# Graph attention and convolution layers over 25,000 edges of 100,000 nodes

A Trainium2 kernel in raw Bass, and a series of changes to it. Each change is traced through the code, then its result is given.

The kernel runs as phases, and inside a phase each engine has its own instruction queue, which the grouped phases build by `pipeline`. With 196 tiles of 128 edges taken four at a time there are 49 groups, and in slot t of a queue each part of lag L handles group t - L, in the order of the list. Groups pass between engines through SBUF rings indexed by `g.ring(2)` or `g.ring(4)` and through fixed 2 KiB PSUM banks. A `wait_ge` on a semaphore orders a reader behind its writer, and a `need` on an earlier count keeps a writer behind the last reader of the slot or bank that it reuses. The attention phase forms logits, a running softmax sum and a normalised residual; the edge phases B to F gather rows, multiply by weights, normalise or rectify, and send rows out.

## The inputs

The reference program's inputs, by name, type and shape:

~~~text
x: float32 [100000, 64]
src: int32 [25000]
dst: int32 [25000]
edge_attr_32: float32 [25000, 32]
L0_gnn_W_msg_w: float32 [64, 160]
L0_gnn_W_msg_b: float32 [64]
L0_gnn_W_w: float32 [128, 160]
L0_gnn_W_b: float32 [128]
L0_gnn_a: float32 [128, 1]
L1_gnn_fc_w: float32 [64, 64]
L1_gnn_fc_b: float32 [64]
L2_gnn_W1: float32 [64, 64]
L2_gnn_b1: float32 [64]
L2_gnn_W2: float32 [64, 64]
L2_gnn_b2: float32 [64]
L3_gnn_W1: float32 [64, 64]
L3_gnn_b1: float32 [64]
L3_gnn_W2: float32 [64, 64]
L3_gnn_b2: float32 [64]
~~~

## The kernel

This version passes the check below. Parts that the changes do not touch are left out, as marked.

~~~python
from contextlib import ExitStack
import concourse.bass as bass
from concourse import mybir
from concourse.alu_op_type import AluOpType as ALU
F32 = mybir.dt.float32
F16 = mybir.dt.float16
I32 = mybir.dt.int32
ACT = mybir.ActivationFunctionType
P = 128
N = 100000
E = 25000
F = 64
EF = 32
TILES = -(-E // P)
EPAD = TILES * P
GT = 4
GROUPS = TILES // GT
W = GT * P
UR = 2 * W
NODE_UNITS = -(-N // UR)
EDGE_UNITS = -(-EPAD // UR)
HALF = TILES // 2
LO = 512
HI = TILES
EPS = 1e-5
FAR = 1e30
ZERO_ROW = EPAD
UNROLL = 4
class Step:
    def __init__(self, h, off):
        self.h, self.off = h, off
    def at(self, c=0):
        return self.h * UNROLL + (self.off + c)
    def back(self, lag):
        return Step(self.h, self.off - lag)
    def ring(self, r):
        return self.off % r
    def turn(self, r):
        return self.h * (UNROLL // r) + self.off // r
def need(eng, sem, value, cap=None):
    if isinstance(value, int):
        if value <= 0:
            return
        if cap is not None:
            value = min(value, cap)
    eng.wait_ge(sem, value)
def pool_need(eng, s, sem, value):
# ... lines 48 to 50 left out
    eng.sem_inc(s["passed"], 1)
def pipeline(eng, n, parts):
    most = max(lag for lag, _ in parts)
    def slot(h, off, check):
        for lag, fn in parts:
            if not check or 0 <= off - lag < n:
                fn(Step(h, off - lag))
    head = -(-(most + UNROLL + 1) // UNROLL) * UNROLL
    tail = n // UNROLL * UNROLL
    for t in range(head):
        slot(0, t, True)
    with eng.Fori(head // UNROLL, tail // UNROLL) as h:
        for j in range(UNROLL):
            slot(h, j, False)
    for t in range(tail, n + most):
        slot(0, t, True)
def build(nc, A, out):
    with ExitStack() as top:
        def sb(name, shape, dt=F32, ctx=top):
            return ctx.enter_context(nc.sbuf_tensor(name, shape, dt))
        def dram(name, shape, dt=F32):
            return nc.dram_tensor(name, shape, dt).ap()
        bank = [top.enter_context(nc.psum_tensor(f"bank{i}", [P, 512], F32)) for i in range(8)]
        C = dict(
            ident=sb("ident", [P, P]), center=sb("center", [P, P]), mean=sb("mean", [P, P]),
            eps=sb("eps", [P, 1]), wconv=sb("wconv", [P, 4, P]), bias=sb("bias", [P, 8]),
            fc=sb("fc", [F + 1, F]), wm_se=sb("wm_se", [96, F]), wm_d=sb("wm_d", [F, F]),
            v_se=sb("v_se", [96, P]), v_d=sb("v_d", [F, P]), c0=sb("c0", [P, 1]),
            take_sum=sb("take_sum", [P, F]),
            src=sb("src_i", [P, TILES], I32), dst=sb("dst_i", [P, TILES], I32),
            scat=sb("scat_i", [P, TILES], I32), slot=sb("slot_i", [P, TILES], I32),
            slotf=sb("slot_f", [P, TILES]), oscale=sb("oscale", [P, TILES]))
        D = dict(
            xs=dram("xs_rows", (EPAD, F)), xd=dram("xd_rows", (EPAD, F)),
            table=dram("node_table", (HI * LO, 2)),
# ... lines 86 to 94 left out
        K = dict(nc=nc, A=A, out=out, bank=bank, C=C, D=D, sb=sb)
# ... lines 96 to 117 left out
def one(name, ctx, nc):
    sem = nc.alloc_semaphore(name)
# ... lines 120 to 133 left out
def index_phase(K, outer):
    nc, A, C, D, bank = K["nc"], K["A"], K["C"], K["D"], K["bank"]
    H = dict(
# ... lines 137 to 140 left out
    with Phase(nc) as ctx:
        def sb(name, shape, dt=F32):
            return ctx.enter_context(nc.sbuf_tensor(name, shape, dt))
# ... lines 144 to 166 left out
        with nc.Block() as block:
            NW = 9 + 8 + 10
            @block.vector
            def _(v):
                n = [0]
                def link(ins):
                    n[0] += 1
                    ins.then_inc(s["v"], 1)
                    v.wait_ge(s["v"], n[0])
                v.memset(ed[:, 0:2, :], N)
                v.memset(ed[:, 2:4, :], -1)
                v.memset(C["wconv"][:, :, :], 0.0)
                v.memset(zrow[:, :], 0.0).then_inc(s["cleared"], 1)
                link(v.memset(C["eps"][:, :], EPS))
                link(v.memset(ones[:, :], 1.0))
                link(v.memset(C["center"][:, :], 0.0))
                link(v.memset(C["mean"][:, :], 0.0))
                link(v.memset(C["take_sum"][:, :], 0.0))
                for i in range(2):
                    link(v.memset(C["center"][i * F:i * F + F, i * F:i * F + F], -1.0 / F))
                    link(v.memset(C["mean"][i * F:i * F + F, i * F:i * F + F], 1.0 / F))
                link(v.memset(C["take_sum"][96:P, :], 1.0 / 32))
                v.wait_ge(s["pool"], 5)
                link(v.tensor_tensor(C["center"][:, :], C["center"][:, :], C["ident"][:, :], ALU.add))
                link(v.tensor_copy(H["io"][:, :], io[:, :]))
                link(v.tensor_copy(tnf[:, :], tn[:, :]))
                link(v.tensor_copy(pnf[:, :], pn[:, :]))
                v.wait_ge(s["weights"], NW * 16)
                link(v.tensor_scalar(a_rep[:, :], ones[:, 0:P], a_col[:, 0:1], None, ALU.mult))
                mark["a"] = n[0]
# ... lines 197 to 233 left out
                    link(v.tensor_copy(lo[:, :], hl[:, 1, :]))
                    link(v.tensor_scalar(clipped[:, :], tf[:, i, :], float(N - 1), None, ALU.min))
                link(v.tensor_copy(C["scat"][:, :], tf[:, 2, :]))
                link(v.tensor_tensor(H["w1"][:, :], tf[:, 3, :], tnf[:, :], ALU.mult))
                link(v.tensor_scalar(H["w2"][:, :], tf[:, 3, :], pnf[:, 0:1], None, ALU.mult))
                v.wait_ge(s["pe"], 4)
                link(v.tensor_copy(C["wm_se"][:, :], bank[6][0:96, 0:F]))
                link(v.tensor_copy(C["wm_d"][:, :], bank[6][0:F, 64:128]))
                link(v.tensor_copy(C["fc"][0:F, :], bank[6][0:F, 128:192]))
                link(v.tensor_copy(C["v_se"][:, :], bank[6][0:96, 256:384]))
                link(v.tensor_copy(C["v_d"][:, :], bank[6][0:F, 384:512]))
                link(v.tensor_copy(C["c0"][:, :], bank[7][:, 0:1]))
            @block.gpsimd
            def _(g):
                g.memset(C["ident"][:, :], 0.0).then_inc(s["pool"], 1)
                g.wait_ge(s["pool"], 1)
                g.affine_select(out=C["ident"][:, :], in_=C["ident"][:, :], compare_op=ALU.not_equal, fill=1.0,
                                base=0, pattern=[[-1, P]], channel_multiplier=1).then_inc(s["pool"], 1)
                g.iota(io[:, :], pattern=[[1, LO]], base=0, channel_multiplier=0).then_inc(s["pool"], 1)
                g.iota(tn[:, :], pattern=[[P, TILES]], base=P, channel_multiplier=0).then_inc(s["pool"], 1)
                g.iota(pn[:, :], pattern=[[0, 1]], base=0, channel_multiplier=1).then_inc(s["pool"], 1)
            @block.sync
            def _(sp):
                def load(dst_ap, src_ap, sem=s["weights"]):
                    sp.dma_start(dst_ap, src_ap).then_inc(sem, 16)
                sp.wait_ge(s["cleared"], 1)
# ... lines 260 to 290 left out
                for row, i in ((D["same"], 0), (D["f2"], 6), (sets[0][:, 1, :], 0), (sets[0][:, 2, :], 5),
                               (sets[1][:, 1, :], 0), (sets[1][:, 2, :], 6)):
                    load(row.rearrange("o (p c) -> (o p) c", c=256), q[:, i, :], s["rows"])
                sp.wait_ge(s["rows"], 12 * 16)
            @block.tensor
            def _(pe):
                pe.wait_ge(s["v"], mark["scan"])
                pe.matmul(bank[0][0:1, 0:HALF], q[:, 4, 255:256], C["ident"][0:HALF, 0:HALF], start=True, stop=True)
                pe.matmul(bank[0][0:1, 128:128 + HALF], q[:, 3, 255:256], C["ident"][0:HALF, 0:HALF],
                          start=True, stop=True).then_inc(s["pe"], 1)
                pe.wait_ge(s["v"], mark["carry"])
                pe.matmul(bank[1][0:HALF, 0:1], carry[0:1, 0:HALF], ones[0:1, 0:1],
                          start=True, stop=True).then_inc(s["pe"], 1)
                for i, a in enumerate((ef[:, 0, :], ef[:, 1, :], q[:, 2, :], q[:, 1, :])):
                    for j in range(2):
                        last = pe.transpose(bank[2 + i][:, 128 * j:128 * j + HALF], a[:, 128 * j:128 * j + P],
                                            C["ident"][0:HALF, 0:HALF])
                last.then_inc(s["pe"], 1)
                pe.wait_ge(s["v"], mark["a"])
                pe.wait_ge(s["weights"], NW * 16)
                pe.transpose(bank[6][0:96, 0:F], wm[:, 0:96], C["ident"][0:F, 0:F])
                pe.transpose(bank[6][0:F, 64:128], wm[:, 96:160], C["ident"][0:F, 0:F])
                pe.transpose(bank[6][0:F, 128:192], fcw[:, :], C["ident"][0:F, 0:F])
                pe.matmul(bank[6][0:96, 256:384], ww[:, 0:96], a_rep[:, :], start=True, stop=True)
                pe.matmul(bank[6][0:F, 384:512], ww[:, 96:160], a_rep[:, :], start=True, stop=True)
                pe.matmul(bank[7][:, 0:1], a_rep[:, :], wb[:, :], start=True, stop=True).then_inc(s["pe"], 1)
            @block.scalar
            def _(act):
                act.wait_ge(s["v"], mark["count"])
                act.activation(q[:, 5:7, :], q[:, 5:7, :], ACT.Sqrt).then_inc(s["evac"], 1)
    return H
def tile_rows(a, g):
    return a[bass.ds(g.at() * W, W), :].rearrange("(t p) f -> p t f", p=P)
def table_phase(K, outer, H):
    nc, A, C, D, bank = K["nc"], K["A"], K["C"], K["D"], K["bank"]
    with Phase(nc) as ctx:
        def sb(name, shape, dt=F32):
            return ctx.enter_context(nc.sbuf_tensor(name, shape, dt))
        R = 4
# ... lines 330 to 341 left out
        with nc.Block() as block:
# ... lines 343 to 359 left out
                def link(ins):
                    n[0] += 1
                    ins.then_inc(s["v"], 1)
                    v.wait_ge(s["v"], n[0])
# ... lines 364 to 373 left out
            def _(act):
                act.wait_ge(s["v"], 2)
                act.activation(deg[:, :, :], deg[:, :, :], ACT.Sqrt).then_inc(s["rooted"], 1)
            @block.tensor
            def _(pe):
                def count(g):
                    k = g.ring(R)
                    first = isinstance(g.at(), int) and g.at() == 0
                    final = isinstance(g.at(), int) and g.at() == TILES - 1
                    pe.wait_ge(s["hot"], g.at(1))
                    for m in range(2):
                        part = slice(m * HALF, m * HALF + HALF)
                        pe.matmul(bank[m][0:HALF, :], s_hi[:, k, part], s_lo[:, k, :], start=first, stop=final,
                                  skip_group_check=True)
                        pe.matmul(bank[2 + m][0:HALF, :], d_h1[:, k, part], d_lo[:, k, :], start=first,
                                  stop=False, skip_group_check=True)
                        last = pe.matmul(bank[2 + m][0:HALF, :], d_h2[:, k, part], d_lo[:, k, :], start=False,
                                         stop=final, skip_group_check=True)
                    last.then_inc(s["counted"], 1)
                pipeline(pe, TILES, [(0, count)])
            @block.gpsimd
            def _(g):
                gather(s, g, K["A"]["x"], N, C["src"], ring, idx_ring, GT, F, s["kept"], 16)
            @block.sync
            def _(sp):
                def keep(g):
                    k = g.ring(2)
                    sp.wait_ge(s["gathered"][k], g.turn(2) * (16 * GT) + 16 * GT)
                    sp.dma_start(tile_rows(D["xs"], g), ring[:, k, :].rearrange("p (t f) -> p t f", f=F)) \
                        .then_inc(s["kept"][k], 16)
                pipeline(sp, GROUPS, [(0, keep)])
                for k in range(2):
                    sp.wait_ge(s["kept"][k], (GROUPS - k + 1) // 2 * 16)
                sp.wait_ge(s["v"], 8)
                sp.dma_start(D["table"].rearrange("(m p l) c -> p m l c", m=2, p=HALF), tab[:, :, :, :]) \
                    .then_inc(s["stored"], 16)
                sp.wait_ge(s["stored"], 16)
CENTER_LAG = {1: 1, 2: 2, 3: 4}
NORM_LAG = {1: 2, 2: 3, 3: 5}
CONV_LAG = {2: 4, 3: 6}
OUT_LAG = 7
def unit_phase(K, kind):
# ... lines 416 to 420 left out
    with Phase(nc) as ctx:
        def sb(name, r, shape=W, dt=F32):
            return ctx.enter_context(nc.sbuf_tensor(f"{kind}_{name}", [P, r, shape], dt))
# ... lines 424 to 454 left out
        with nc.Block() as block:
# ... lines 456 to 496 left out
                def _(g):
                    gather(s, g, A["x"], N, C["dst"], fetch_ring, idx_ring, 2, F, s["kept"], 16)
                    look_up(K, s, g, tab_ring, idx_ring)
            @block.tensor
            def _(pe):
                def turn(g):
                    pe.wait_ge(s["loaded"][g.ring(4)], g.turn(4) * 16 + 16)
                    need(pe, s["xT"], g.at(), n)
                    for j in range(GT):
                        last = pe.transpose(bank[0][:, j * P:j * P + P], x_in[:, g.ring(4), j * P:j * P + P],
                                            C["ident"][:, :])
                    last.then_inc(s["turned"], 1)
                def center(i, src, ready, r):
                    def part(g):
                        pe.wait_ge(ready, g.at(1))
                        need(pe, s["h"][i], g.at())
                        pe.matmul(bank[i][:, :], C["center"][:, :], src[:, g.ring(r), :], start=True, stop=True) \
                            .then_inc(s["centered"][i], 1)
                    return CENTER_LAG[i], part
                def variance(i):
                    def part(g):
                        pe.wait_ge(s["squared"][i], g.at(1))
                        for j in norms:
                            need(pe, s["std"][j], g.at(NORM_LAG[i] - NORM_LAG[j] + (1 if j < i else 0)), n)
                        pe.matmul(bank[4][:, :], C["mean"][:, :], square[:, i - 1, :], start=True, stop=True) \
                            .then_inc(s["var"][i], 1)
                    return NORM_LAG[i], part
# ... lines 524 to 540 left out
                def turn_back(g):
                    pe.wait_ge(s["x4"], g.at(1))
                    need(pe, s["out_rows"], g.at())
                    for j in range(GT):
                        last = pe.transpose(bank[7][:, j * P:j * P + P], x4[:, g.ring(2), j * P:j * P + P],
                                            C["ident"][:, :])
                    last.then_inc(s["outT"], 1)
# ... lines 548 to 609 left out
            def _(v):
# ... lines 611 to 657 left out
                pipeline(v, n, parts)
def gather(s, eng, table, rows, idx, ring, idx_ring, per, width, reader, count):
    def fetch(g):
        k = g.ring(2)
        pool_need(eng, s, reader[k], g.turn(2) * count)
        eng.tensor_copy(idx_ring[:, k, 0:per], idx[:, bass.ds(g.at() * per, per)]).then_inc(s["indexed"], 1)
        pool_need(eng, s, s["indexed"], g.at(1))
        for j in range(per):
            eng.indirect_dma_start(
                out=ring[:, k, j * width:(j + 1) * width], out_offset=None, in_=table,
                in_offset=bass.IndirectOffsetOnAxis(ap=idx_ring[:, k, j:j + 1], axis=0),
                bounds_check=rows - 1, oob_is_err=False).then_inc(s["gathered"][k], 16)
    pipeline(eng, TILES // per, [(0, fetch)])
    for k in range(2):
        eng.wait_ge(s["gathered"][k], (TILES // per - k + 1) // 2 * 16 * per)
def look_up(K, s, eng, ring, idx_ring):
    C = K["C"]
    def fetch(g):
        k = g.ring(2)
        pool_need(eng, s, s["copied"], g.at(-1) * 2)
# ... lines 678 to 692 left out
def mask_phase(K):
    nc, C, D, bank = K["nc"], K["C"], K["D"], K["bank"]
    with Phase(nc) as ctx:
        loc = ctx.enter_context(nc.sbuf_tensor("loc", [P, 2, TILES], F32))
        turned = ctx.enter_context(nc.sbuf_tensor("mask_rows", [HALF, 3, 2, P], F32))
# ... lines 698 to 700 left out
            def _(v):
                v.tensor_copy(C["slot"][:, :], C["slotf"][:, :])
                v.tensor_scalar(loc[:, 0, :], C["slotf"][:, :], float(ZERO_ROW), None, ALU.is_equal).then_inc(s["made"], 1)
                v.wait_ge(s["made"], 1)
                v.tensor_tensor(loc[:, 1, :], loc[:, 0, :], C["oscale"][:, :], ALU.mult).then_inc(s["made"], 1)
                v.wait_ge(s["turned"], 1)
                for i in range(3):
                    last = v.tensor_copy(turned[:, i, :, :].rearrange("p j c -> p (j c)"), bank[i][0:HALF, 0:2 * P])
                last.then_inc(s["copied"], 1)
            @block.tensor
            def _(pe):
                pe.wait_ge(s["made"], 2)
                for i, a in enumerate((loc[:, 0, :], loc[:, 1, :], C["oscale"][:, :])):
                    for j in range(2):
                        last = pe.transpose(bank[i][0:HALF, j * P:j * P + P], a[:, j * HALF:(j + 1) * HALF],
                                            C["ident"][:, :])
                last.then_inc(s["turned"], 1)
            @block.sync
            def _(sp):
                sp.wait_ge(s["copied"], 1)
                for i, row in enumerate((D["row_sets"][1][:, 0, :], D["row_sets"][0][:, 0, :], D["osc"])):
                    sp.dma_start(row.rearrange("o (j t c) -> (o t) j c", j=2, t=HALF), turned[:, i, :, :]) \
                        .then_inc(s["stored"], 16)
                sp.wait_ge(s["stored"], 48)
def pair_cols(pairs, g):
    return pairs[bass.ds(g.at() * (GT // 2), GT // 2), :, :].rearrange("q (h f) n -> f (q h) n", h=2)
def cols(a, g):
    return a[:, bass.ds(g.at() * W, W)]
def spread(row, g, partitions):
    return row[:, bass.ds(g.at() * W, W)].broadcast_to([partitions, W])
def attention_phase(K):
    nc, A, C, D, bank = K["nc"], K["A"], K["C"], K["D"], K["bank"]
    n = GROUPS
    with Phase(nc) as ctx:
        def sb(name, p, r, w=W):
            return ctx.enter_context(nc.sbuf_tensor(f"at_{name}", [p, r, w], F32))
# ... lines 737 to 749 left out
        with nc.Block() as block:
            @block.sync
            def _(sp):
# ... lines 753 to 779 left out
                def keep(g):
                    k = g.ring(2)
                    sp.wait_ge(s["res"], g.at(1))
                    sp.dma_start(cols(D["res"][0], g), res[:, k, :]).then_inc(s["res_stored"][k], 16)
                def keep_rows(g):
                    k = g.ring(2)
                    sp.wait_ge(s["rows"], g.at(1))
                    sp.dma_start(tile_rows(D["rows"][0], g), rows[:, k, :].rearrange("p (t f) -> p t f", f=F)) \
                        .then_inc(s["rows_stored"][k], 16)
# ... lines 789 to 793 left out
            def loaded(g):
                return g.turn(4) * 64 + (80 if isinstance(g.at(), int) and g.at() == n - 1 else 64)
            @block.gpsimd
            def _(g):
                g.memset(edge_in[:, :, :], 1.0).then_inc(s["filled"], 1)
            @block.tensor
            def _(pe):
                def turn_edges(g):
                    k = g.ring(4)
                    pe.wait_ge(s["loaded"][k], loaded(g))
                    need(pe, s["edge_copied"], g.at())
                    pe.sem_inc(s["pe_passed"], 1)
                    for t in range(GT):
                        last = pe.matmul(bank[0][64:P, t * P:t * P + P], edge_in[:, k, t * 64:t * 64 + 64],
                                         C["ident"][:, :], start=True, stop=True)
                    last.then_inc(s["edge_turned"], 1)
                def logits(g):
                    k = g.ring(4)
                    pe.wait_ge(s["edge_copied"], g.at(1))
                    need(pe, s["z"], g.at())
                    pe.sem_inc(s["pe_passed"], 1)
                    pe.matmul(bank[1][:, :], C["v_se"][:, :], feat[0:96, k, :], start=True, stop=False)
                    pe.matmul(bank[1][:, :], C["v_d"][:, :], hd[:, k, :], start=False, stop=True).then_inc(s["logits"], 1)
                def mix(g):
                    k = g.ring(2)
                    pe.wait_ge(s["total"], g.at(1))
                    need(pe, s["agg"], g.at())
                    pe.sem_inc(s["pe_passed"], 1)
                    pe.matmul(bank[2][0:F, :], C["wm_se"][:, :], total[0:96, k, :], start=True, stop=True)
                    pe.matmul(bank[3][0:F, :], C["take_sum"][:, :], total[:, k, :], start=True, stop=True)
                    pe.matmul(bank[4][0:F, :], C["wm_d"][:, :], hd[:, g.ring(4), :], start=True, stop=True) \
                        .then_inc(s["mixed"], 1)
                def center(g):
                    pe.wait_ge(s["x1"], g.at(1))
                    need(pe, s["h1"], g.at())
                    pe.sem_inc(s["pe_passed"], 1)
                    pe.matmul(bank[5][0:F, :], C["center"][0:F, 0:F], x1[:, g.ring(4), :], start=True, stop=True) \
                        .then_inc(s["centered"], 1)
                def variance(g):
                    pe.wait_ge(s["squared"], g.at(1))
                    need(pe, s["std"], g.at())
                    pe.sem_inc(s["pe_passed"], 1)
                    pe.matmul(bank[6][0:F, :], C["mean"][0:F, 0:F], square[:, g.ring(2), :], start=True, stop=True) \
                        .then_inc(s["var"], 1)
                def turn(g):
                    pe.wait_ge(s["h1"], g.at(1))
                    need(pe, s["rows"], g.at())
                    pe.sem_inc(s["pe_passed"], 1)
                    for t in range(GT):
                        last = pe.transpose(bank[7][:, t * F:t * F + F], h1[:, g.ring(2), t * P:t * P + P],
                                            C["ident"][0:F, 0:F])
                    last.then_inc(s["turned"], 1)
                pipeline(pe, n, [(3, mix), (5, variance), (1, logits), (6, turn), (0, turn_edges), (4, center)])
            @block.scalar
            def _(act):
                act.preload_act_table_set("natural_log_exp_and_others")
                def copy_edges(g):
                    act.wait_ge(s["edge_turned"], g.at(1))
                    need(act, s["part"], g.at(-3), n)
                    need(act, s["logits"], g.at(-3), n)
                    act.activation(feat[F:P, g.ring(4), :], bank[0][F:P, :], ACT.Copy).then_inc(s["edge_copied"], 1)
                def bias_logits(g):
                    act.wait_ge(s["logits"], g.at(1))
                    need(act, s["logit"], g.at(-1), n)
                    act.activation(z[:, g.ring(2), :], bank[1][:, :], ACT.Identity, bias=C["c0"][:, 0:1]) \
                        .then_inc(s["z"], 1)
                def weights(g):
                    k = g.ring(2)
                    act.wait_ge(s["dd"], g.at(1))
                    need(act, s["total"], g.at(-1), n)
                    act.activation(decay[:, k, :], da[:, k, :], ACT.Exp).then_inc(s["decay"], 1)
                    act.wait_ge(s["db"], g.at(1))
                    need(act, s["part"], g.at(-1), n)
                    act.activation(weight[:, k, :], db[:, k, :], ACT.Exp).then_inc(s["weight"], 1)
                def invert_sum(g):
                    k = g.ring(2)
                    act.wait_ge(s["mixed"], g.at(1))
                    act.activation(lnsum[:, k, :], bank[3][0:F, :], ACT.Ln).then_inc(s["lnsum"], 1)
                    act.wait_ge(s["lnsum"], g.at(1))
                    need(act, s["scaled"], g.at(-1), n)
                    act.activation(inv[:, k, :], lnsum[:, k, :], ACT.Exp, scale=-1.0).then_inc(s["inv"], 1)
                def relu_agg(g):
                    k = g.ring(2)
                    act.wait_ge(s["agg"], g.at(1))
                    need(act, s["x1"], g.at(-1), n)
                    act.activation(relu[:, k, :], agg[:, k, :], ACT.Relu, bias=C["bias"][0:F, 4:5]).then_inc(s["relu"], 1)
                def squares(g):
                    act.wait_ge(s["centered"], g.at(1))
                    need(act, s["var"], g.at(-1), n)
                    act.activation(square[:, g.ring(2), :], bank[5][0:F, :], ACT.Square).then_inc(s["squared"], 1)
                def deviation(g):
                    k = g.ring(2)
                    act.wait_ge(s["var"], g.at(1))
                    act.activation(std[:, k, :], bank[6][0:F, :], ACT.Ln, bias=C["eps"][0:F, 0:1]).then_inc(s["std"], 1)
                    act.wait_ge(s["std"], g.at(1))
                    need(act, s["h1"], g.at(-1), n)
                    act.activation(rstd[:, k, :], std[:, k, :], ACT.Exp, scale=-0.5).then_inc(s["rstd"], 1)
                def copy_rows(g):
                    act.wait_ge(s["turned"], g.at(1))
                    need(act, s["rows_stored"][g.ring(2)], g.turn(2) * 16)
                    act.activation(rows[:, g.ring(2), :], bank[7][:, 0:GT * F], ACT.Copy).then_inc(s["rows"], 1)
                pipeline(act, n, [(3, invert_sum), (5, deviation), (1, bias_logits), (3, relu_agg), (6, copy_rows),
                                  (0, copy_edges), (4, squares), (1, weights)])
            @block.vector
            def _(v):
                def residual(g):
                    k = g.ring(2)
                    v.wait_ge(s["relu"], g.at(1))
                    v.wait_ge(s["loaded_x"][g.ring(4)], g.turn(4) * 16 + 16)
                    need(v, s["centered"], g.at(-1), n)
                    need(v, s["res"], g.at(-1), n)
                    v.tensor_tensor(x1[:, g.ring(4), :], xd[:, g.ring(4), :], relu[:, k, :], ALU.add).then_inc(s["x1"], 1)
                def sum_runs(g):
                    k = g.ring(2)
                    v.wait_ge(s["weight"], g.at(1))
                    need(v, s["total"], g.at(-1), n)
                    v.tensor_tensor(part[:, k, :], feat[:, g.ring(4), :], weight[:, k, :], ALU.mult) \
                        .then_inc(s["part"], 1)
                    v.wait_ge(s["part"], g.at(1))
                    v.wait_ge(s["decay"], g.at(1))
                    need(v, s["mixed"], g.at(-1), n)
                    need(v, s["total"], g.at())
                    first = isinstance(g.at(), int) and g.at() == 0
                    v.tensor_tensor_scan(total[:, k, :], decay[:, k, :], part[:, k, :],
                                         0.0 if first else total[:, 1 - k, W - 1:W], ALU.mult, ALU.add) \
                        .then_inc(s["total"], 1)
                def maxima(g):
                    k = g.ring(2)
                    first = isinstance(g.at(), int) and g.at() == 0
# ... lines 923 to 942 left out
                    need(v, s["decay"], g.at(-1), n)
                    v.tensor_tensor(da[:, k, :], seam[:, k, :], peak[:, k, 0:W], ALU.add).then_inc(s["da"], 1)
                    v.wait_ge(s["da"], g.at(1))
                    v.tensor_tensor(da[:, k, :], da[:, k, :], peak[:, k, 1:W + 1], ALU.subtract).then_inc(s["dd"], 1)
                def divide(g):
                    k = g.ring(2)
                    v.wait_ge(s["inv"], g.at(1))
# ... lines 950 to 952 left out
                    need(v, s["relu"], g.at(-1), n)
                    v.tensor_tensor(agg[:, k, :], bank[4][0:F, :], scaled[:, k, :], ALU.add).then_inc(s["agg"], 1)
                def normalise(g):
                    k = g.ring(2)
                    v.wait_ge(s["rstd"], g.at(1))
                    need(v, s["turned"], g.at(-1), n)
                    need(v, s["res"], g.at(-1), n)
                    v.scalar_tensor_tensor(h1[:, k, :], bank[5][0:F, :], 0.0, rstd[:, k, :], ALU.max, ALU.mult) \
                        .then_inc(s["h1"], 1)
                    v.wait_ge(s["h1"], g.at(1))
                    need(v, s["res_stored"][k], g.turn(2) * 16)
                    v.tensor_tensor(res[:, k, :], x1[:, g.ring(4), :], h1[:, k, :], ALU.add).then_inc(s["res"], 1)
                def seams(g):
                    k = g.ring(2)
                    v.wait_ge(s["loaded"][g.ring(4)], loaded(g))
                    need(v, s["dd"], g.at(-1), n)
                    v.tensor_scalar(seam[:, k, :], same[:, g.ring(4), :], FAR, -FAR, ALU.mult, ALU.add).then_inc(s["seam"], 1)
                pipeline(v, n, [(4, residual), (2, sum_runs), (3, divide), (5, normalise), (1, maxima), (0, seams)])
def edge_phase(K, stage):
    nc, A, C, D, bank = K["nc"], K["A"], K["C"], K["D"], K["bank"]
    n = GROUPS
    i = "BCDEF".index(stage)
    first, mid, norm, last = stage == "B", stage in "CE", stage in "BD", stage == "F"
    KR = F + 1 if first else F
    weight = C["fc"][:, :] if first else C["wconv"][0:F, i - 1, 0:F]
    bias = None if first else C["bias"][0:F, i - 1:i]
    with Phase(nc) as ctx:
        def sb(name, p, r, w=W, dt=F32):
            return ctx.enter_context(nc.sbuf_tensor(f"{stage}_{name}", [p, r, w], dt))
# ... lines 982 to 984 left out
        sets = ctx.enter_context(nc.sbuf_tensor(f"{stage}_sets", [KR, 4, 3, W], F32))
# ... lines 986 to 989 left out
        SCALE = 4 if norm else 3
        TURN_BACK = SCALE + 1 if not last else 3
# ... lines 992 to 996 left out
        NL = 2 + 1 + norm + 2 * last
# ... lines 998 to 1008 left out
        with nc.Block() as block:
            @block.sync
            def _(sp):
# ... lines 1012 to 1042 left out
                def keep_x(g):
                    k = g.ring(4)
                    sp.wait_ge(s["x"], g.at(1))
                    sp.dma_start(cols(D["res"][2], g), x[:, k, :]).then_inc(s["kept_x"][k], 16)
                def keep_rows(g):
                    k = g.ring(2)
                    sp.wait_ge(s["rows"], g.at(1))
                    sp.dma_start(tile_rows(D["rows"][i + 1], g), rows[:, k, :].rearrange("p (t f) -> p t f", f=F)) \
                        .then_inc(s["rows_stored"][k], 16)
# ... lines 1052 to 1061 left out
            def loaded(g):
                return g.turn(4) * (16 * NL) + 16 * NL
            @block.gpsimd
            def _(gp):
                def fetch(g):
                    k = g.ring(2)
                    pool_need(gp, s, s["gs"] if first else s["turned"], g.at(-1))
                    gp.tensor_copy(idx_ring[:, k, :], C["slot"][:, bass.ds(g.at() * GT, GT)]).then_inc(s["indexed"], 1)
                    pool_need(gp, s, s["indexed"], g.at(1))
                    for j in range(GT):
                        gp.indirect_dma_start(
                            out=ring[:, k, j * F:(j + 1) * F], out_offset=None, in_=D["rows"][i],
                            in_offset=bass.IndirectOffsetOnAxis(ap=idx_ring[:, k, j:j + 1], axis=0),
                            bounds_check=EPAD, oob_is_err=False).then_inc(s["gathered"][k], 16)
                def send(g):
                    k = g.ring(2)
                    pool_need(gp, s, s["sent"][k], g.turn(2) * (16 * GT))
                    gp.tensor_copy(sent_idx[:, k, :], C["scat"][:, bass.ds(g.at() * GT, GT)]).then_inc(s["sent_indexed"], 1)
                    pool_need(gp, s, s["sent_indexed"], g.at(1))
                    pool_need(gp, s, s["rows"], g.at(1))
                    for j in range(GT):
                        gp.indirect_dma_start(
                            out=K["out"], out_offset=bass.IndirectOffsetOnAxis(ap=sent_idx[:, k, j:j + 1], axis=0),
                            in_=rows[:, k, j * F:(j + 1) * F], in_offset=None,
                            bounds_check=N - 1, oob_is_err=False).then_inc(s["sent"][k], 16)
                pipeline(gp, n, [(0, fetch)] + ([(TURN_BACK + 1, send)] if last else []))
                if last:
                    for k in range(2):
                        gp.wait_ge(s["sent"][k], (n - k + 1) // 2 * 16 * GT)
            @block.tensor
            def _(pe):
                def turn(g):
                    k = g.ring(2)
                    if first:
                        pe.wait_ge(s["gs"], g.at(1))
                    else:
                        pe.wait_ge(s["gathered"][k], g.turn(2) * (16 * GT) + 16 * GT)
                    need(pe, s["part"], g.at(-1), n)
                    pe.sem_inc(s["pe_passed"], 1)
                    for t in range(GT):
                        fin = pe.transpose(bank[k][0:F, t * P:t * P + P], src_turned[:, k, t * F:t * F + F],
                                           C["ident"][:, :])
                    fin.then_inc(s["turned"], 1)
                def product(g):
                    k = g.ring(2)
                    pe.wait_ge(s["total"] if first else s["full"], g.at(1))
                    need(pe, s["scaled"], g.at(-1), n)
                    pe.sem_inc(s["pe_passed"], 1)
                    pe.matmul(bank[2 + k][0:F, :], weight, (total if first else full)[:, k, :],
                              start=True, stop=True).then_inc(s["product"], 1)
                def center(g):
                    pe.wait_ge(s["x"], g.at(1))
                    need(pe, s["h"], g.at(-1), n)
                    pe.sem_inc(s["pe_passed"], 1)
                    pe.matmul(bank[4 + 3 * g.ring(2)][0:F, :], C["center"][0:F, 0:F], x[:, g.ring(4), :], start=True, stop=True) \
                        .then_inc(s["centered"], 1)
                def variance(g):
                    pe.wait_ge(s["squared"], g.at(1))
                    need(pe, s["std"], g.at())
                    pe.sem_inc(s["pe_passed"], 1)
                    pe.matmul(bank[5][0:F, :], C["mean"][0:F, 0:F], square[:, g.ring(2), :], start=True, stop=True) \
                        .then_inc(s["var"], 1)
                def turn_back(g):
                    pe.wait_ge(made_last, g.at(1))
                    need(pe, s["rows"], g.at())
                    pe.sem_inc(s["pe_passed"], 1)
                    for t in range(GT):
                        fin = pe.transpose(bank[6][:, t * F:t * F + F],
                                           hs_buf[:, g.ring(4 if last else 2), t * P:t * P + P], C["ident"][0:F, 0:F])
                    fin.then_inc(s["turned_back"], 1)
                parts = [(1, turn), (2, product)] + ([(4, variance)] if norm else []) + [(TURN_BACK, turn_back)]
                pipeline(pe, n, parts + ([(3, center)] if norm else []))
            @block.scalar
            def _(act):
                act.preload_act_table_set("natural_log_exp_and_others")
                def relu(g):
                    k = g.ring(2)
                    act.wait_ge(s["scaled"], g.at(1))
                    need(act, s["hs"], g.at(-1), n)
                    act.activation(h[:, k, :], scaled[:, k, :], ACT.Relu, bias=bias).then_inc(s["h"], 1)
                def squares(g):
                    act.wait_ge(s["centered"], g.at(1))
                    need(act, s["var"], g.at(-1), n)
                    act.activation(square[:, g.ring(2), :], bank[4 + 3 * g.ring(2)][0:F, :], ACT.Square).then_inc(s["squared"], 1)
                def deviation(g):
                    k = g.ring(2)
                    act.wait_ge(s["var"], g.at(1))
                    act.activation(std[:, k, :], bank[5][0:F, :], ACT.Ln, bias=C["eps"][0:F, 0:1]).then_inc(s["std"], 1)
                    act.wait_ge(s["std"], g.at(1))
                    need(act, s["h"], g.at(-1), n)
                    act.activation(rstd[:, k, :], std[:, k, :], ACT.Exp, scale=-0.5).then_inc(s["rstd"], 1)
                def copy_rows(g):
                    k = g.ring(2)
                    act.wait_ge(s["turned_back"], g.at(1))
                    if last:
                        need(act, s["sent"][k], g.turn(2) * (16 * GT))
                    else:
                        need(act, s["rows_stored"][k], g.turn(2) * 16)
                    act.activation(rows[:, k, :], bank[6][:, 0:GT * F], ACT.Copy).then_inc(s["rows"], 1)
                parts = ([(2, relu)] if mid else []) + ([(4, deviation)] if norm else [])
                pipeline(act, n, parts + [(TURN_BACK, copy_rows)] + ([(3, squares)] if norm else []))
            @block.vector
            def _(v):
                def finish(g):
                    k = g.ring(2)
                    v.wait_ge(s["product"], g.at(1))
                    need(v, s["h"] if mid else (s["y"] if last else s["x"]), g.at(-1), n)
                    v.tensor_tensor(scaled[:, k, :], bank[2 + k][0:F, :], factor[:, g.ring(4), :], ALU.mult) \
# ... lines 1170 to 1178 left out
                    if first:
                        v.tensor_tensor(x[:, g.ring(4), :], scaled[:, k, :], base[:, g.ring(4), :], ALU.add).then_inc(s["x"], 1)
                    elif norm:
                        v.scalar_tensor_tensor(x[:, g.ring(4), :], scaled[:, k, :], bias, base[:, g.ring(4), :],
                                               ALU.add, ALU.add).then_inc(s["x"], 1)
                    else:
                        need(v, s["x"], g.at(-1), n)
                        v.scalar_tensor_tensor(y[:, k, :], scaled[:, k, :], bias, h3in[:, g.ring(4), :],
                                               ALU.add, ALU.add).then_inc(s["y"], 1)
                        v.wait_ge(s["y"], g.at(1))
                        v.scalar_tensor_tensor(x[:, g.ring(4), :], y[:, k, :], 0.0, base[:, g.ring(4), :],
                                               ALU.max, ALU.add).then_inc(s["x"], 1)
                def sum_runs(g):
                    k = g.ring(2)
                    start = isinstance(g.at(), int) and g.at() == 0
# ... lines 1194 to 1201 left out
                    v.tensor_tensor_scan(total[:, k, :], same[:, g.ring(4), :], part[:, g.ring(4), :],
                                         0.0 if start else total[:, 1 - k, W - 1:W], ALU.mult, ALU.add) \
                        .then_inc(s["total"], 1)
                    if not first:
                        v.wait_ge(s["total"], g.at(1))
                        need(v, s["product"], g.at(-1), n)
                        v.tensor_tensor(full[:, k, :], total[:, k, :], before[:, g.ring(4), :], ALU.add) \
                            .then_inc(s["full"], 1)
                def normalise(g):
                    k = g.ring(2)
                    v.wait_ge(s["rstd"], g.at(1))
# ... lines 1213 to 1217 left out
                    if first:
                        v.wait_ge(s["h"], g.at(1))
                        kept_free(v, g)
                        v.tensor_tensor(res[:, k, :], x[:, g.ring(4), :], h[:, k, :], ALU.add).then_inc(s["res"], 1)
                def scale(g):
                    k = g.ring(2)
# ... lines 1224 to 1226 left out
                    if norm:
                        v.wait_ge(s["loaded_late"][g.ring(4)], g.turn(4) * 16 + 16)
                    v.tensor_tensor(hs[:, k, :], h[:, k, :], (nfactor if norm else factor)[:, g.ring(4), :],
                                    ALU.mult).then_inc(s["hs"], 1)
                def give(g):
# ... lines 1232 to 1236 left out
                    if first:
                        v.wait_ge(s["gathered"][k], g.turn(2) * (16 * GT) + 16 * GT)
                        need(v, s["turned"], g.at(-1), n)
                        v.tensor_tensor(
# ... lines 1241 to 1246 left out
_INS = ["x", "src", "dst", "edge_attr_32", "L0_gnn_W_msg_w", "L0_gnn_W_msg_b", "L0_gnn_W_w", "L0_gnn_W_b",
        "L0_gnn_a", "L1_gnn_fc_w", "L1_gnn_fc_b", "L2_gnn_W1", "L2_gnn_b1", "L2_gnn_W2", "L2_gnn_b2",
        "L3_gnn_W1", "L3_gnn_b1", "L3_gnn_W2", "L3_gnn_b2"]
def kernel(**inputs):
# ... lines 1251 to 1256 left out
    for name in _INS:
        a = _np.ascontiguousarray(inputs[name])
        arrays[f"in_{name}_dram"] = a
        args[name] = nc.dram_tensor(f"in_{name}_dram", a.shape, _mybir.dt.from_np(a.dtype),
                                    kind="ExternalInput").ap()
    out = nc.dram_tensor("out_0_dram", (N, F), F32, kind="ExternalOutput").ap()
# ... lines 1263 to 1266 left out
~~~

## The check

Each version is built for the chip and then run in the instruction-level simulator with its race detector on. The run must end, and the outputs must be finite and agree with the reference within bounds. A version can fail by a data race (a PSUM bank conflict among them), a semaphore race, a deadlock, NaN or inf, wrong values, a read of memory that it has not written, or a refusal by the build. The simulator fills memory that was never written with NaN and refuses most reads of bytes that still belong to an earlier tile.

## Change 1, to the kernel above

~~~diff
--- before.py
+++ after.py
@@ -902,7 +902,7 @@
                     v.wait_ge(s["loaded_x"][g.ring(4)], g.turn(4) * 16 + 16)
                     need(v, s["centered"], g.at(-1), n)
                     need(v, s["res"], g.at(-1), n)
-                    v.tensor_tensor(x1[:, g.ring(4), :], xd[:, g.ring(4), :], relu[:, k, :], ALU.add).then_inc(s["x1"], 1)
+                    v.tensor_tensor(x1[:, k, :], xd[:, g.ring(4), :], relu[:, k, :], ALU.add).then_inc(s["x1"], 1)
                 def sum_runs(g):
                     k = g.ring(2)
                     v.wait_ge(s["weight"], g.at(1))
@@ -961,13 +961,13 @@
                         .then_inc(s["h1"], 1)
                     v.wait_ge(s["h1"], g.at(1))
                     need(v, s["res_stored"][k], g.turn(2) * 16)
-                    v.tensor_tensor(res[:, k, :], x1[:, g.ring(4), :], h1[:, k, :], ALU.add).then_inc(s["res"], 1)
+                    v.tensor_tensor(res[:, k, :], x1[:, k, :], h1[:, k, :], ALU.add).then_inc(s["res"], 1)
                 def seams(g):
                     k = g.ring(2)
                     v.wait_ge(s["loaded"][g.ring(4)], loaded(g))
                     need(v, s["dd"], g.at(-1), n)
                     v.tensor_scalar(seam[:, k, :], same[:, g.ring(4), :], FAR, -FAR, ALU.mult, ALU.add).then_inc(s["seam"], 1)
-                pipeline(v, n, [(4, residual), (2, sum_runs), (3, divide), (5, normalise), (1, maxima), (0, seams)])
+                pipeline(v, n, [(4, residual), (2, sum_runs), (1, maxima), (3, divide), (4, normalise), (0, seams)])
 def edge_phase(K, stage):
     nc, A, C, D, bank = K["nc"], K["A"], K["C"], K["D"], K["bank"]
     n = GROUPS
~~~

The change makes residual and normalise index x1 by k, moves normalise to lag 4 in the vector pipeline, and places maxima ahead of divide. Two things are to be checked: whether center, indexing x1 with g.ring(4), reads the slot that residual wrote for that group, and whether everything behind s["rstd"] can complete while the vector engine waits in normalise at lag 4.

`residual` is the only printed writer of `x1`, and with `k = g.ring(2)` it fills slots 0 and 1 alone. `center` still multiplies `x1[:, g.ring(4), :]`. Groups 0 and 1 index the same slot both ways. Group 2 is written to slot 0 while `center` reads slot 2, and `pe.wait_ge(s["x1"], g.at(1))` counts three residuals without naming a slot.

`normalise` of group g stands in vector slot g+4. The scalar queue reaches `deviation` of g in slot g+5, behind `weights` of g+3 and `invert_sum` of g+2. Those need `maxima` of g+3, `sum_runs` of g+2 and `divide` of g+1, all issued in vector slot g+4 ahead of `normalise`. Of group g, `squares` and `variance` need `residual`, which is first in that slot, and `center` behind it; their other waits are on earlier groups. No circle closes there.

The queues therefore reach `center` of group 2. Slot 2 of `x1` has never been written, so the simulator refuses the read. On a chip, groups with remainder 2 or 3 modulo 4 would be centred from leftover bytes.

Verdict: it reads memory that it has not written, or goes out of bounds.

Result: the version read memory that it had not written, or went out of bounds.

~~~text
RuntimeError: Attempt to read data for sbuf tensor at_x1 (id: 137) accessed memory that's uninitialized
~~~

## Change 2, to the kernel above

~~~diff
--- before.py
+++ after.py
@@ -827,7 +827,7 @@
                     pe.wait_ge(s["x1"], g.at(1))
                     need(pe, s["h1"], g.at())
                     pe.sem_inc(s["pe_passed"], 1)
-                    pe.matmul(bank[5][0:F, :], C["center"][0:F, 0:F], x1[:, g.ring(4), :], start=True, stop=True) \
+                    pe.matmul(bank[5][0:F, :], C["center"][0:F, 0:F], x1[:, g.ring(2), :], start=True, stop=True) \
                         .then_inc(s["centered"], 1)
                 def variance(g):
                     pe.wait_ge(s["squared"], g.at(1))
@@ -843,7 +843,7 @@
                         last = pe.transpose(bank[7][:, t * F:t * F + F], h1[:, g.ring(2), t * P:t * P + P],
                                             C["ident"][0:F, 0:F])
                     last.then_inc(s["turned"], 1)
-                pipeline(pe, n, [(3, mix), (5, variance), (1, logits), (6, turn), (0, turn_edges), (4, center)])
+                pipeline(pe, n, [(1, logits), (3, mix), (4, center), (0, turn_edges), (5, turn), (4, variance)])
             @block.scalar
             def _(act):
                 act.preload_act_table_set("natural_log_exp_and_others")
@@ -892,8 +892,8 @@
                     act.wait_ge(s["turned"], g.at(1))
                     need(act, s["rows_stored"][g.ring(2)], g.turn(2) * 16)
                     act.activation(rows[:, g.ring(2), :], bank[7][:, 0:GT * F], ACT.Copy).then_inc(s["rows"], 1)
-                pipeline(act, n, [(3, invert_sum), (5, deviation), (1, bias_logits), (3, relu_agg), (6, copy_rows),
-                                  (0, copy_edges), (4, squares), (1, weights)])
+                pipeline(act, n, [(1, bias_logits), (3, invert_sum), (4, squares), (0, copy_edges), (1, weights),
+                                  (3, relu_agg), (4, deviation), (5, copy_rows)])
             @block.vector
             def _(v):
                 def residual(g):
~~~

The change makes the attention phase's center read x1 through g.ring(2) and gives the tensor and scalar pipelines a new order, with variance and deviation at lag 4 and turn and copy_rows at lag 5. Two things are to be checked: whether the reordered waits can all be met without a cycle between engines, and whether center reads the x1 slot that residual wrote for that group.

`normalise` of group g is in vector slot g+5 and waits for `deviation` of g, in scalar slot g+4, which waits for `variance` of g in tensor slot g+4. Ahead of that `variance` stands `turn` of g-1, which needs `normalise` of g-1 in vector slot g+4, and that needs `deviation` of g-1 from scalar slot g+3. `weights` of g+3, ahead of `deviation` of g, needs `maxima` of g+3 in vector slot g+4, behind the same `normalise` of g-1. Each dependence on a normalisation steps one slot back, so no circle closes.

`residual` writes `x1[:, g.ring(4), :]`, so group 2 goes to slot 2. `center` reads `x1[:, g.ring(2), :]`, which for group 2 is slot 0. `residual` of group 4, the next writer of slot 0, waits for `s["centered"]` at 3, so slot 0 still holds group 0.

The read is ordered and initialised, so no race arises. Every group with remainder 2 or 3 modulo 4 centres the `x1` of the group two before it; `squares` and `normalise` take `bank[5]` from that, and the outputs are wrong.

Verdict: it gives wrong values.

Result: the version gave wrong values.

~~~text
output 0 (100000, 64): relative error 1.614e-01 (under 2e-2 is asked for); farthest at (71137, 4): 10.747451782226562 for 0.29117336869239807
~~~

## Change 3, to the kernel above

~~~diff
--- before.py
+++ after.py
@@ -1084,7 +1084,7 @@
                             out=K["out"], out_offset=bass.IndirectOffsetOnAxis(ap=sent_idx[:, k, j:j + 1], axis=0),
                             in_=rows[:, k, j * F:(j + 1) * F], in_offset=None,
                             bounds_check=N - 1, oob_is_err=False).then_inc(s["sent"][k], 16)
-                pipeline(gp, n, [(0, fetch)] + ([(TURN_BACK + 1, send)] if last else []))
+                pipeline(gp, n, [(0, fetch)] + ([(5, send)] if last else []))
                 if last:
                     for k in range(2):
                         gp.wait_ge(s["sent"][k], (n - k + 1) // 2 * 16 * GT)
@@ -1111,9 +1111,9 @@
                               start=True, stop=True).then_inc(s["product"], 1)
                 def center(g):
                     pe.wait_ge(s["x"], g.at(1))
-                    need(pe, s["h"], g.at(-1), n)
+                    need(pe, s["h"], g.at())
                     pe.sem_inc(s["pe_passed"], 1)
-                    pe.matmul(bank[4 + 3 * g.ring(2)][0:F, :], C["center"][0:F, 0:F], x[:, g.ring(4), :], start=True, stop=True) \
+                    pe.matmul(bank[4][0:F, :], C["center"][0:F, 0:F], x[:, g.ring(4), :], start=True, stop=True) \
                         .then_inc(s["centered"], 1)
                 def variance(g):
                     pe.wait_ge(s["squared"], g.at(1))
@@ -1123,14 +1123,14 @@
                         .then_inc(s["var"], 1)
                 def turn_back(g):
                     pe.wait_ge(made_last, g.at(1))
-                    need(pe, s["rows"], g.at())
+                    need(pe, s["rows"], g.at(-1), n)
                     pe.sem_inc(s["pe_passed"], 1)
                     for t in range(GT):
-                        fin = pe.transpose(bank[6][:, t * F:t * F + F],
+                        fin = pe.transpose(bank[6 + g.ring(2)][:, t * F:t * F + F],
                                            hs_buf[:, g.ring(4 if last else 2), t * P:t * P + P], C["ident"][0:F, 0:F])
                     fin.then_inc(s["turned_back"], 1)
-                parts = [(1, turn), (2, product)] + ([(4, variance)] if norm else []) + [(TURN_BACK, turn_back)]
-                pipeline(pe, n, parts + ([(3, center)] if norm else []))
+                parts = [(2, product)] + ([(3, center)] if norm else []) + [(4, turn_back)]
+                pipeline(pe, n, parts + ([(3, variance)] if norm else []) + [(0, turn)])
             @block.scalar
             def _(act):
                 act.preload_act_table_set("natural_log_exp_and_others")
~~~

The change puts the edge phase's center in bank[4] alone, alternates turn_back between bank[6] and bank[7], and alters the tensor pipeline's lags and the lag of send. Two things are to be checked: whether squares and copy_rows read the banks that center and turn_back fill for the same group, and whether the new tensor order can advance against the unchanged scalar and vector pipelines.

`turn_back` now fills `bank[6 + g.ring(2)]`, while `copy_rows` still reads `bank[6][:, 0:GT * F]` for every group. Group 1 is transposed into `bank[7]`, and `copy_rows` of group 1 reads `bank[6]`. `turn_back` of group 2 writes `bank[6]` again behind `need(pe, s["rows"], g.at(-1), n)`, a count of 1, which covers `copy_rows` of group 0 only.

In stage B `TURN_BACK` is 5. Scalar slot 6 holds `deviation` of 2, `copy_rows` of 1, then `squares` of 3. Tensor slot 6 holds `product` of 4, `center` of 3, then `turn_back` of 2. `center` of 3 needs `s["h"]` at 3, so `normalise` of 2, which needs `deviation` of 2. The tensor queue can thus advance, synchronised with the scalar queue only up to the instruction before `copy_rows` of 1.

The transpose and that read meet on `bank[6]` unordered. The Trainium skill's PSUM page makes this a collision on one bank and quadrant. `squares` of group 1 also reads `bank[7]` where `center` wrote `bank[4]`; that spoils values, compared only after the run, so the race comes first.

Verdict: it fails with a data race.

Result: the version failed with a data race.

~~~text
PsumBankConflict: PSUM bank conflict (core 0): PE WRITE(bank6) and the earlier Activation READ(bank6) both use PSUM bank 6, partitions 0-31, and nothing orders them: the earlier instruction is Activation instruction #2226 and engine PE is only synchronized with Activation instructions through #2225. Two engines may not access one 2048-byte PSUM bank within the same 32-partition quadrant at the same time, reads included and whether or not their bytes overlap (here partitions 0-127 on Activation and 0-127 on PE): the bank is one single-ported RAM per partition and the hardware does not arbitrate. On trn2 the NEFF runs to completion and NRT reports TRAINIUM_NC_ERROR_TYPE_PSUM_COLLISION (NRT_EXEC_COMPLETED_WITH_ERR, code 1004), a colliding read can return corrupted data and a colliding Activation or DVE write is mostly dropped; measured for every pairing of a PE write, an Activation read or write and a DVE read or write in one block, clean across quadrants and across banks. Order the two with a semaphore wait, or put them on different banks. (neuron-cc's scheduler fences such pairs, in a pass concourse does not run; Tile serializes the accesses to each PSUM bank.)
[cut]
~~~

## Change 4, to the kernel above

~~~diff
--- before.py
+++ after.py
@@ -74,9 +74,9 @@
         C = dict(
             ident=sb("ident", [P, P]), center=sb("center", [P, P]), mean=sb("mean", [P, P]),
             eps=sb("eps", [P, 1]), wconv=sb("wconv", [P, 4, P]), bias=sb("bias", [P, 8]),
-            fc=sb("fc", [F + 1, F]), wm_se=sb("wm_se", [96, F]), wm_d=sb("wm_d", [F, F]),
+            fc=sb("fc", [F + 1, F]), wm_d=sb("wm_d", [F, F]),
             v_se=sb("v_se", [96, P]), v_d=sb("v_d", [F, P]), c0=sb("c0", [P, 1]),
-            take_sum=sb("take_sum", [P, F]),
+            wm_sum=sb("wm_sum", [P, P]),
             src=sb("src_i", [P, TILES], I32), dst=sb("dst_i", [P, TILES], I32),
             scat=sb("scat_i", [P, TILES], I32), slot=sb("slot_i", [P, TILES], I32),
             slotf=sb("slot_f", [P, TILES]), oscale=sb("oscale", [P, TILES]))
@@ -181,11 +181,11 @@
                 link(v.memset(ones[:, :], 1.0))
                 link(v.memset(C["center"][:, :], 0.0))
                 link(v.memset(C["mean"][:, :], 0.0))
-                link(v.memset(C["take_sum"][:, :], 0.0))
+                link(v.memset(C["wm_sum"][:, :], 0.0))
                 for i in range(2):
                     link(v.memset(C["center"][i * F:i * F + F, i * F:i * F + F], -1.0 / F))
                     link(v.memset(C["mean"][i * F:i * F + F, i * F:i * F + F], 1.0 / F))
-                link(v.memset(C["take_sum"][96:P, :], 1.0 / 32))
+                link(v.memset(C["wm_sum"][96:P, F:P], 1.0 / 32))
                 v.wait_ge(s["pool"], 5)
                 link(v.tensor_tensor(C["center"][:, :], C["center"][:, :], C["ident"][:, :], ALU.add))
                 link(v.tensor_copy(H["io"][:, :], io[:, :]))
@@ -237,7 +237,7 @@
                 link(v.tensor_tensor(H["w1"][:, :], tf[:, 3, :], tnf[:, :], ALU.mult))
                 link(v.tensor_scalar(H["w2"][:, :], tf[:, 3, :], pnf[:, 0:1], None, ALU.mult))
                 v.wait_ge(s["pe"], 4)
-                link(v.tensor_copy(C["wm_se"][:, :], bank[6][0:96, 0:F]))
+                link(v.tensor_copy(C["wm_sum"][0:96, 0:F], bank[6][0:96, 0:F]))
                 link(v.tensor_copy(C["wm_d"][:, :], bank[6][0:F, 64:128]))
                 link(v.tensor_copy(C["fc"][0:F, :], bank[6][0:F, 128:192]))
                 link(v.tensor_copy(C["v_se"][:, :], bank[6][0:96, 256:384]))
@@ -819,8 +819,7 @@
                     pe.wait_ge(s["total"], g.at(1))
                     need(pe, s["agg"], g.at())
                     pe.sem_inc(s["pe_passed"], 1)
-                    pe.matmul(bank[2][0:F, :], C["wm_se"][:, :], total[0:96, k, :], start=True, stop=True)
-                    pe.matmul(bank[3][0:F, :], C["take_sum"][:, :], total[:, k, :], start=True, stop=True)
+                    pe.matmul(bank[2][:, :], C["wm_sum"][:, :], total[:, k, :], start=True, stop=True)
                     pe.matmul(bank[4][0:F, :], C["wm_d"][:, :], hd[:, g.ring(4), :], start=True, stop=True) \
                         .then_inc(s["mixed"], 1)
                 def center(g):
@@ -868,7 +867,7 @@
                 def invert_sum(g):
                     k = g.ring(2)
                     act.wait_ge(s["mixed"], g.at(1))
-                    act.activation(lnsum[:, k, :], bank[3][0:F, :], ACT.Ln).then_inc(s["lnsum"], 1)
+                    act.activation(lnsum[:, k, :], bank[2][F:P, :], ACT.Ln).then_inc(s["lnsum"], 1)
                     act.wait_ge(s["lnsum"], g.at(1))
                     need(act, s["scaled"], g.at(-1), n)
                     act.activation(inv[:, k, :], lnsum[:, k, :], ACT.Exp, scale=-1.0).then_inc(s["inv"], 1)
@@ -900,8 +899,8 @@
                     k = g.ring(2)
                     v.wait_ge(s["relu"], g.at(1))
                     v.wait_ge(s["loaded_x"][g.ring(4)], g.turn(4) * 16 + 16)
-                    need(v, s["centered"], g.at(-1), n)
-                    need(v, s["res"], g.at(-1), n)
+                    need(v, s["centered"], g.at(-3), n)
+                    need(v, s["res"], g.at(-3), n)
                     v.tensor_tensor(x1[:, g.ring(4), :], xd[:, g.ring(4), :], relu[:, k, :], ALU.add).then_inc(s["x1"], 1)
                 def sum_runs(g):
                     k = g.ring(2)
@@ -1129,7 +1128,7 @@
                         fin = pe.transpose(bank[6][:, t * F:t * F + F],
                                            hs_buf[:, g.ring(4 if last else 2), t * P:t * P + P], C["ident"][0:F, 0:F])
                     fin.then_inc(s["turned_back"], 1)
-                parts = [(1, turn), (2, product)] + ([(4, variance)] if norm else []) + [(TURN_BACK, turn_back)]
+                parts = ([(1, turn), (2, product)] if mid or last else [(2, product), (1, turn)]) + ([(4, variance)] if norm else []) + [(TURN_BACK, turn_back)]
                 pipeline(pe, n, parts + ([(3, center)] if norm else []))
             @block.scalar
             def _(act):
~~~

The change merges wm_se and take_sum into wm_sum with one matmul into bank[2], loosens two waits in residual, and swaps turn and product for two edge stages. Two things are to be checked: whether both halves of bank[2] hold what the separate matmuls gave, and whether the g.at(-3) waits on s["centered"] and s["res"] cover every reader of the x1 slot being overwritten.

`wm_sum` is zeroed, then `wm_sum[96:P, F:P]` is set to 1/32 and `wm_sum[0:96, 0:F]` takes the transposed weights, each step linked on `s["v"]`. Output rows 0 to 63 of `bank[2]` get the weights times `total[0:96]` plus zero times rows 96 to 127. Rows 64 to 127 get the 1/32 sum of rows 96 to 127, which `bank[2][F:P, :]` hands to `Ln`. `s["mixed"]` rides on the later `bank[4]` matmul, and matmuls complete in program order (the Trainium skill, TensorE page). The next `mix` waits for `s["agg"]`, signalled after `divide` waited for `s["inv"]`, so the `Ln` read is over before `bank[2]` is rewritten.

`residual` of group 8 overwrites slot 0, last held by group 4. Both `g.at(-3)` waits ask for 5, the increments of groups 0 to 4. The printed readers of `x1` are `center`, which signals `s["centered"]`, and the `res` addition, which signals `s["res"]`. Both are covered exactly.

The swapped edge parts keep `turn` of g in slot g+1 and `product` of g in slot g+2. `product` of g, now ahead of `turn` of g+1, waits for the sums of group g and the scaling of group g-2, and the `turn` of both groups went out in earlier slots.

Verdict: it passes the check.

Result: the version passed the check.

## Change 5, on top of change 4

~~~diff
--- before.py
+++ after.py
@@ -891,8 +891,8 @@
                     act.wait_ge(s["turned"], g.at(1))
                     need(act, s["rows_stored"][g.ring(2)], g.turn(2) * 16)
                     act.activation(rows[:, g.ring(2), :], bank[7][:, 0:GT * F], ACT.Copy).then_inc(s["rows"], 1)
-                pipeline(act, n, [(3, invert_sum), (5, deviation), (1, bias_logits), (3, relu_agg), (6, copy_rows),
-                                  (0, copy_edges), (4, squares), (1, weights)])
+                pipeline(act, n, [(1, bias_logits), (3, invert_sum), (5, deviation), (6, copy_rows),
+                                  (0, copy_edges), (4, squares), (1, weights), (3, relu_agg)])
             @block.vector
             def _(v):
                 def residual(g):
@@ -966,7 +966,7 @@
                     v.wait_ge(s["loaded"][g.ring(4)], loaded(g))
                     need(v, s["dd"], g.at(-1), n)
                     v.tensor_scalar(seam[:, k, :], same[:, g.ring(4), :], FAR, -FAR, ALU.mult, ALU.add).then_inc(s["seam"], 1)
-                pipeline(v, n, [(4, residual), (2, sum_runs), (3, divide), (5, normalise), (1, maxima), (0, seams)])
+                pipeline(v, n, [(4, residual), (2, sum_runs), (1, maxima), (3, divide), (5, normalise), (0, seams)])
 def edge_phase(K, stage):
     nc, A, C, D, bank = K["nc"], K["A"], K["C"], K["D"], K["bank"]
     n = GROUPS
~~~

The change moves relu_agg to the end of the attention phase's scalar pipeline and places maxima ahead of divide in the vector pipeline. Two things are to be checked: whether weights, now ahead of relu_agg, can always receive s["dd"] from maxima without waiting on work queued behind it, and whether residual still receives s["relu"] for its group from a relu_agg that can already have run.

`weights` of group g is in scalar slot g+1 and waits for `maxima` of g in vector slot g+1. Ahead of that `maxima` stand `residual` of g-3, fed by `relu_agg` of g-3 in scalar slot g, and `sum_runs` of g-1, fed by `weights` of g-1 in scalar slot g. `bias_logits` of g is first in scalar slot g+1, and its `logits` stands in tensor slot g+1 behind `mix` of g-2 and `variance` of g-4, which are fed from vector slot g and scalar slot g. `maxima` also needs `s["decay"]` at g-1, which is `weights` of g-2. Nothing on this path is queued behind `weights` of g.

`relu_agg` of g closes scalar slot g+3, and `residual` of g opens vector slot g+4. `relu_agg` needs `s["agg"]` from `divide` of g in vector slot g+3, which needs `invert_sum` of g, earlier in the same scalar slot. `squares` of g-1, also ahead of it, needs `center` of g-1 and so `normalise` of g-2. That stands in vector slot g+3 and needs `deviation` of g-2, which precedes `squares` in scalar slot g+3. `weights` of g+2 needs `maxima` of g+2, ahead of `divide` in vector slot g+3.

So `relu_agg` completes without `residual` of its own group, and every wait is met.

Verdict: it passes the check.

Result: the version passed the check.

## Change 6, on top of change 5

~~~diff
--- before.py
+++ after.py
@@ -826,7 +826,7 @@
                     pe.wait_ge(s["x1"], g.at(1))
                     need(pe, s["h1"], g.at())
                     pe.sem_inc(s["pe_passed"], 1)
-                    pe.matmul(bank[5][0:F, :], C["center"][0:F, 0:F], x1[:, g.ring(4), :], start=True, stop=True) \
+                    pe.matmul(bank[5][0:F, :], C["center"][0:F, 0:F], x1[:, g.ring(2), :], start=True, stop=True) \
                         .then_inc(s["centered"], 1)
                 def variance(g):
                     pe.wait_ge(s["squared"], g.at(1))
@@ -842,7 +842,7 @@
                         last = pe.transpose(bank[7][:, t * F:t * F + F], h1[:, g.ring(2), t * P:t * P + P],
                                             C["ident"][0:F, 0:F])
                     last.then_inc(s["turned"], 1)
-                pipeline(pe, n, [(3, mix), (5, variance), (1, logits), (6, turn), (0, turn_edges), (4, center)])
+                pipeline(pe, n, [(1, logits), (3, mix), (4, center), (0, turn_edges), (5, turn), (4, variance)])
             @block.scalar
             def _(act):
                 act.preload_act_table_set("natural_log_exp_and_others")
@@ -867,7 +867,7 @@
                 def invert_sum(g):
                     k = g.ring(2)
                     act.wait_ge(s["mixed"], g.at(1))
-                    act.activation(lnsum[:, k, :], bank[2][F:P, :], ACT.Ln).then_inc(s["lnsum"], 1)
+                    act.activation(lnsum[:, k, :], bank[3][0:F, :], ACT.Ln).then_inc(s["lnsum"], 1)
                     act.wait_ge(s["lnsum"], g.at(1))
                     need(act, s["scaled"], g.at(-1), n)
                     act.activation(inv[:, k, :], lnsum[:, k, :], ACT.Exp, scale=-1.0).then_inc(s["inv"], 1)
~~~

The change makes center read x1 through g.ring(2), reorders the attention phase's tensor pipeline with turn at lag 5 and variance at lag 4, and points invert_sum at bank[3]. Two things are to be checked: whether the x1 slot center reads is the one residual wrote for that group, and whether bank[3][0:F, :] holds that group's sums when s["mixed"] is signalled.

`residual` fills `x1[:, g.ring(4), :]`, and `center` now reads `x1[:, g.ring(2), :]`. The two agree for groups 0 and 1. Group 2 is written to slot 2 and read from slot 0, where group 0 still lies, so this is a fault of values that starts at `center` of group 2, in tensor slot 6.

In the version it starts from, `mix` issues two matmuls: `wm_sum` into `bank[2][:, :]`, whose rows 64 to 127 are the sums, and `wm_d` into `bank[4][0:F, :]`, which signals `s["mixed"]`. No matmul of the attention phase targets `bank[3]`. `s["mixed"]` at 1 therefore says nothing of `bank[3]`, and `invert_sum` of group 0 takes `Ln` of leftovers from other phases. The unit phase's `center` with i = 3 writes there through `C["center"]`, whose outputs sum to zero over each 64 rows, so every column has an entry at or below zero.

`Ln` of such entries is not finite. `invert_sum` of group 0 runs in scalar slot 3, before `center` reaches group 2, so the non-finite result is met first.

Verdict: it produces NaN or inf.

Result: the version produced NaN or inf.

~~~text
NonfiniteError: dt.float32@bank3_set:[[512, 64], [1, 512]]_acted has 19970 nan elements, 60.943603515625%
~~~
